# A change to a kernel

A Trainium2 kernel in raw Bass. Each change is traced through the code before it is run; then its result is given, and at the end why.

## The inputs

From the reference program:

~~~python
kernel_name = 'mk_flamingo_gated_d2_seqx_r8_b98d10'
~~~

The reference program's inputs, by name, type and shape:

~~~text
x: float32 [32, 128, 128]
ctx_1024: float32 [32, 128, 128]
g_xattn: float32 [2]
g_ffn: float32 [2]
L0_xattn_Wq: float32 [128, 128]
L0_xattn_bq: float32 [128]
L0_xattn_Wk: float32 [128, 128]
L0_xattn_bk: float32 [128]
L0_xattn_Wv: float32 [128, 128]
L0_xattn_bv: float32 [128]
L0_xattn_Wo: float32 [128, 128]
L0_xattn_bo: float32 [128]
L0_ffn_ln_scale: float32 [128]
L0_ffn_ln_bias: float32 [128]
L0_ffn_attn_w: float32 [128, 128]
L0_ffn_attn_b: float32 [128]
L0_ffn_gate_w: float32 [8, 128]
L0_ffn_w1: float32 [8, 128, 512]
L0_ffn_b1: float32 [8, 512]
L0_ffn_w2: float32 [8, 512, 128]
L0_ffn_b2: float32 [8, 128]
L0_ffn_next_w: float32 [128, 128]
L0_ffn_next_b: float32 [128]
L1_xattn_Wq: float32 [128, 1024]
L1_xattn_Wk: float32 [128, 1024]
L1_xattn_Wv: float32 [128, 1024]
L1_xattn_Wo: float32 [1024, 128]
L1_xattn_bo: float32 [128]
L1_ffn_router_w: float32 [8, 128]
L1_ffn_gate_w: float32 [8, 352, 128]
L1_ffn_up_w: float32 [8, 352, 128]
L1_ffn_down_w: float32 [8, 128, 352]
~~~

## The kernel

This version passes the check below. Parts that the changes do not touch are left out, as marked.

~~~python
from contextlib import ExitStack
import numpy as np
import concourse.bass as bass
from concourse import mybir
ALU = mybir.AluOpType
ACT = mybir.ActivationFunctionType
F32 = mybir.dt.float32
F16 = mybir.dt.float16
BF16 = mybir.dt.bfloat16
I32 = mybir.dt.int32
AX = mybir.AxisListType
P = 128
B = 32
# ... lines 14 to 19 stand in the diff
H0 = 4
I1 = 352
CHUNKS = ((0, 128), (128, 128), (256, 96))
EPS = 1e-5
TILES = B + E - 1
# ... lines 25 to 31 left out
def both_products(nc, out, pairs, start=True, stop=True):
    last = None
    for n, (lhsT, rhs) in enumerate(pairs):
        last = nc.tensor.matmul(out, lhsT, rhs, start=start and n == 0, stop=stop and n == len(pairs) - 1,
                                skip_group_check=True)
# ... lines 37 to 39 left out
def prepare(nc, ctx, normed, raw, A, k):
    def sb(name, shape, dt=F32):
        return ctx.enter_context(nc.sbuf_tensor(name, shape, dt))
    k.x_sb = sb("x_sb", [P, B + AHEAD, ROW])
    k.ctx_sb = sb("ctx_sb", [P, B + 3, P])
    k.cT = sb("cT", [P, 2, B + 2, P], F16)
    k.cT_hi, k.cT_lo = k.cT[:, 0], k.cT[:, 1]
    k.ident = sb("ident", [P, P])
    k.gates = sb("gates", [P, 4])
# ... lines 49 to 54 stand in the diff
    k.bias0 = sb("bias0", [P, 3])
    k.bv0 = sb("bv0", [P, P])
    k.bo = sb("bo", [P, 2, P])
    k.attn_wT = sb("attn_wT", [P, P])
    k.next_wT = sb("next_wT", [P, P])
    k.ffn_cols = sb("ffn_cols", [P, 4])
    k.b1 = sb("b1", [P, E, H0])
    k.b2 = sb("b2", [P, E])
    k.w1 = sb("w1", [P, E, H0 * P])
    k.w2 = sb("w2", [P, E, H0, P])
# ... lines 65 to 70 stand in the diff
    k.up_lo = sb("up_lo", [P, E, I1], F16)
    k.downT = sb("downT", [P, 3, E, P])
    k.routerT = sb("routerT", [P, E])
    k.tile_expert = sb("tile_expert", [1, TILES // TILES_STEP], I32)
    k.tile_row = sb("tile_row", [1, LISTED], I32)
# ... lines 76 to 81 left out
    k.big = raw.enter_context(nc.sbuf_tensor("big", [P, 3, H * HD1], F32))
    k.big_out = raw.enter_context(nc.sbuf_tensor("big_out", [P, 8, P], F32))
    k.gu = raw.enter_context(nc.sbuf_tensor("gu", [P, 2, 3, E, P], F32))
    k.down = k.AM[:, :, :, :].rearrange("p a h n -> p (a h n)").bitcast(F32)[:, 0:E * I1].rearrange("p (e i) -> p e i", e=E)
    k.late_landed = ctx.enter_context(nc.semaphore("late_landed"))
    with ExitStack() as tmp:
        def tb(name, shape, dt=F32):
            return tmp.enter_context(nc.sbuf_tensor(name, shape, dt))
        def sem(name):
            return tmp.enter_context(nc.semaphore(name))
        small = tb("small", [P, 6, P])
        numbers = tb("numbers", [P, B], I32)
        router = tb("router", [E, P])
# ... lines 95 to 102 stand in the diff
                for g, name in enumerate(("g_xattn", "g_ffn")):
                    sp.dma_start(k.gates[:, 2 * g:2 * g + 2], on_all(A[name])).then_inc(g_landed, 16)
                for n, name in enumerate(("L0_xattn_Wq", "L0_xattn_Wk", "L0_xattn_Wv", "L0_xattn_Wo",
                                          "L0_ffn_attn_w", "L0_ffn_next_w")):
                    sp.dma_start(small[:, n, :], A[name]).then_inc(small_landed, 16)
                sp.dma_start(router[:, :], A["L1_ffn_router_w"]).then_inc(small_landed, 16)
                load_tokens(sp, A, k, 0, k.x_landed)
                for n, name in enumerate(("L0_xattn_bq", "L0_xattn_bk")):
                    sp.dma_start(k.bias0[:, n:n + 1], column(A[name])).then_inc(k.x_landed, 16)
# ... lines 112 to 118 stand in the diff
            def _(pool):
                nc.gpsimd.memset(k.ident[:, :], 0.0).then_inc(const_ready, 1)
                nc.gpsimd.iota(numbers[:, :], pattern=[[P, B]], base=0, channel_multiplier=1).then_inc(numbered, 1)
                pool.wait_ge(const_ready, 1)
# ... lines 123 to 137 stand in the diff
                nc.scalar.activation(k.tg[:, :], k.gates[:, :], ACT.Tanh).then_inc(tg_ready, 1)
            @block.tensor
            def _(pe):
                pe.wait_ge(const_ready, 2)
                pe.wait_ge(small_landed, 16 * 7)
                for n in range(6):
                    nc.tensor.transpose(banks[n][:, 0:P], small[:, n, :], k.ident[:, :]).then_inc(moved_ready, 1)
                pe.wait_ge(centred, 3)
                nc.tensor.transpose(banks[6][:, 0:E], router_c[:, :], k.ident[0:E, 0:E]).then_inc(moved_ready, 1)
            @block.vector
# ... lines 148 to 161 stand in the diff
                nc.vector.bn_aggr(router_bn[:, 6:8], router_bn[:, 0:6]).then_inc(centred, 1)
                dve.wait_ge(centred, 2)
                nc.vector.tensor_scalar(router_c[:, :], router[:, :], router_bn[:, 6:7], None, ALU.subtract).then_inc(centred, 1)
                for n in range(3):
                    dve.wait_ge(moved_ready, n + 1)
                    nc.vector.tensor_copy(k.w0T_hi[:, n, :], banks[n][:, 0:P]).then_inc(split_hi, 1)
                for n in range(3):
                    dve.wait_ge(split_hi, n + 1)
                    nc.vector.tensor_tensor(k.w0T_lo[:, n, :], banks[n][:, 0:P], k.w0T_hi[:, n, :], ALU.subtract).then_inc(split_hi, 1)
                dve.wait_ge(moved_ready, 7)
                dve.wait_ge(tg_ready, 1)
                nc.vector.tensor_scalar(k.wo0[:, :], banks[3][:, 0:P], k.tg[:, 0:1], None, ALU.mult).then_inc(split_hi, 1)
                nc.vector.tensor_copy(k.attn_wT[:, :], banks[4][:, 0:P]).then_inc(split_hi, 1)
# ... lines 175 to 181 stand in the diff
    return v.rearrange("(p a) -> p a", a=1)
LOADS = 4
FIRST_LOADS = 16 * (2 + 5)
TOKEN_LOADS = 16 * 2 * (LOADS - 1)
def load_tokens(sp, A, k, n, landed):
    some = slice(n * (B // LOADS), (n + 1) * (B // LOADS))
    sp.dma_start(k.x_sb[:, some, 0:P], A["x"][some].rearrange("b t d -> t b d")).then_inc(landed, 16)
    sp.dma_start(k.ctx_sb[:, some, :], A["ctx_1024"][some].rearrange("b t d -> t b d")).then_inc(landed, 16)
def load_weights(nc, sp, A, k):
    late, ffn0 = 0, 0
    for n, name in enumerate(("L1_xattn_Wq", "L1_xattn_Wk", "L1_xattn_Wv")):
        sp.dma_start(k.big[:, n, :], A[name]).then_inc(k.late_landed, 16)
        late += 16
    sp.dma_start(k.big_out[:, :, :], A["L1_xattn_Wo"].rearrange("(j p) n -> p j n", p=P)).then_inc(k.late_landed, 16)
    for w, name in enumerate(("L1_ffn_gate_w", "L1_ffn_up_w")):
        for c, (c0, rows) in enumerate(CHUNKS):
            sp.dma_start(k.gu[0:rows, w, c, :, :], A[name][:, c0:c0 + rows, :].rearrange("e i h -> i e h")).then_inc(k.late_landed, 16)
            late += 16
    sp.dma_start(k.down, A["L1_ffn_down_w"].rearrange("e h i -> h e i")).then_inc(k.late_landed, 16)
    late += 32
    for n, name in enumerate(("L0_ffn_ln_scale", "L0_ffn_ln_bias", "L0_ffn_attn_b", "L0_ffn_next_b")):
        sp.dma_start(k.ffn_cols[:, n:n + 1], column(A[name])).then_inc(k.ffn0_landed, 16)
        ffn0 += 16
    sp.dma_start(k.w1[:, :, :], A["L0_ffn_w1"].rearrange("e d h -> d e h")).then_inc(k.ffn0_landed, 16)
    sp.dma_start(k.w2[:, :, :, :].rearrange("p e c n -> p (e c) n"),
                 A["L0_ffn_w2"].rearrange("e (c p) n -> p (e c) n", p=P)).then_inc(k.ffn0_landed, 16)
    with nc.allow_non_contiguous_dma(reason="small bias columns"):
        sp.dma_start(k.b1[:, :, :].rearrange("p e c -> p (e c)"),
                     A["L0_ffn_b1"].rearrange("e (c p) -> p (e c)", p=P)).then_inc(k.ffn0_landed, 16)
        sp.dma_start(k.b2[:, :], A["L0_ffn_b2"].rearrange("e p -> p e")).then_inc(k.ffn0_landed, 16)
# ... lines 212 to 215 left out
class Norms:
    def __init__(self, nc, ctx, k):
        def sb(name, shape):
            return ctx.enter_context(nc.sbuf_tensor("n_" + name, shape, F32))
        def sem(name):
# ... lines 221 to 229 left out
        self.primed, self.bn_done, self.stats_ready, self.var_ready, self.rstd_ready, self.once_ready, self.twice_ready = map(
            sem, "primed bn_done stats_ready var_ready rstd_ready once_ready twice_ready".split())
# ... lines 232 to 238 left out
    def statistics(self, dve, g, w, s):
# ... lines 240 to 248 left out
        nc.vector.tensor_scalar(self.var[:, s, :], self.stats[:, s, :, 1], EPS, None, ALU.add).then_inc(self.var_ready, 1)
# ... lines 250 to 258 left out
def prepare_second_layer(nc, k, norms):
    with ExitStack() as ctx:
        def sem(name):
# ... lines 262 to 264 left out
        moved, split_hi, dve_out, act_out = map(sem, "moved split_hi dve_out act_out".split())
# ... lines 266 to 270 left out
        BIG = len(jobs)
# ... lines 272 to 295 left out
        with nc.Block() as block:
# ... lines 297 to 302 left out
            def _(pe):
                pe.wait_ge(k.late_landed, k.late_total)
                for n, (kind, parts, _) in enumerate(jobs):
                    first = max(n - 7, BIG if kind == "m" else 0)
                    if first > 0:
                        if jobs[first - 1][2][0] == "act" or kind == "m":
                            pe.wait_ge(act_out, outs(first, "act"))
                        if jobs[first - 1][2][0] != "act" or kind == "m":
                            pe.wait_ge(dve_out, outs(first, "dve"))
                    at = 0
                    for part in parts:
# ... lines 314 to 317 left out
                        else:
                            last = nc.tensor.matmul(banks[n % 8][:, at:at + P], part[0], part[1], start=True, stop=True)
# ... lines 320 to 322 left out
            def _(act):
                for n, (_, _, target) in enumerate(jobs):
                    if target[0] == "act":
                        act.wait_ge(moved, n + 1)
                        nc.scalar.activation(target[1], source(n), ACT.Copy).then_inc(act_out, 1)
                    elif target[0] != "dve":
                        act.wait_ge(moved, n + 1)
                        nc.scalar.activation(target[1], source(n), ACT.Identity, scale=target[0]).then_inc(split_hi, 1)
            @block.vector
            def _(dve):
# ... lines 333 to 335 left out
                for n, (_, _, target) in enumerate(jobs):
# ... lines 337 to 344 left out
                    elif target[0] != "act":
                        splits += 1
                        dve.wait_ge(split_hi, splits)
                        nc.vector.scalar_tensor_tensor(out=target[2], in0=source(n), scalar=target[0], in1=target[1],
                                                       op0=ALU.mult, op1=ALU.subtract).then_inc(dve_out, 1)
def normalise(nc, pool, stats, x_b, out, work, s, count):
    nc.gpsimd.tensor_tensor(work[:, 0:1], stats[:, 1:2], work[:, 3:4], ALU.add).then_inc(s, 1)
# ... lines 352 to 355 left out
    return nc.gpsimd.tensor_tensor(out, out, work[:, 1:2].broadcast_to([P, P]), ALU.mult)
def first_attention(nc, A, k):
    R = 4
    with ExitStack() as ctx:
        def sb(name, shape, dt=F32):
            return ctx.enter_context(nc.sbuf_tensor("l0_" + name, shape, dt))
        def sem(name):
# ... lines 363 to 369 left out
        bias_row = sb("bias_row", [P, P])
        T_hi = sb("T_hi", [P, P], F16)
        T_lo = sb("T_lo", [P, P], F16)
        qk_hi = sb("qk_hi", [P, 2, P], F16)
        qk_lo = sb("qk_lo", [P, 2, P], F16)
# ... lines 375 to 394 stand in the diff
        with nc.Block() as block:
            @block.sync
            def _(sp):
                for n in range(1, LOADS):
                    load_tokens(sp, A, k, n, tokens_landed)
                k.late_total, k.ffn0_total = load_weights(nc, sp, A, k)
            @block.vector
            def _(dve):
# ... lines 403 to 412 left out
                def transposed_lo(n):
                    dve.wait_ge(T_hi_ready, 2 * n + 2)
                    nc.vector.tensor_tensor(T_lo[:, :], front_bank[:, 0:P], T_hi[:, :], ALU.subtract).then_inc(T_lo_ready, 1)
                    nc.vector.tensor_tensor(row(k.cT_lo, n), front_bank[:, P:2 * P], row(k.cT_hi, n), ALU.subtract).then_inc(T_lo_ready, 1)
                def projected_lo(n):
                    dve.wait_ge(qk_hi_ready, 2 * n + 2)
                    for m in range(2):
                        nc.vector.scalar_tensor_tensor(out=qk_lo[:, m, :], in0=front_bank[:, (2 + m) * P:(3 + m) * P],
                                                       scalar=k.bias0[:, m:m + 1], in1=qk_hi[:, m, :],
                                                       op0=ALU.add, op1=ALU.subtract).then_inc(qk_lo_ready, 1)
                def values(n, w):
# ... lines 424 to 439 stand in the diff
                    nc.vector.reciprocal(inv[:, :], O[:, :, D0]).then_inc(inv_ready, 1)
                    dve.wait_ge(inv_ready, n + 1)
                    nc.vector.tensor_tensor(heads_out[:, :].rearrange("p (h d) -> p h d", h=H), O[:, :, 0:D0],
                                            inv[:, :].rearrange("p (h a) -> p h a", a=1).broadcast_to([P, H, D0]), ALU.mult)\
                        .then_inc(heads_ready, 1)
                def heads_transposed(n):
                    dve.wait_ge(heads_moved, n + 1)
                    nc.vector.tensor_copy(headsT[:, :], misc_bank[:, 2 * P:3 * P]).then_inc(headsT_ready, 1)
                def add_to_x(n):
                    dve.wait_ge(projected, n + 1)
                    dve.wait_ge(bias_added, n + 1)
# ... lines 451 to 458 stand in the diff
                    dve.wait_ge(xn_ready, 2 * n + 4)
                    statistics(n + 3, 1 - w)
                    if not first:
                        heads_transposed(n - 1)
                    for r in range(R):
# ... lines 464 to 466 left out
                        if r == 1 and not first:
                            add_to_x(n - 1)
                for n in range(3):
# ... lines 470 to 473 left out
                    if n == 1:
                        nc.vector.tensor_scalar(bias_row[:, :], k.bo[:, 0, :], k.tg[:, 0:1], None, ALU.mult).then_inc(primed, 1)
                        nc.vector.memset(neg_maxT[:, :], 0.0).then_inc(primed, 1)
                        nc.vector.memset(V[:, :, :, :], 1.0).then_inc(primed, 1)
                transposed_lo(0)
# ... lines 479 to 485 stand in the diff
                step(0, 0, first=True)
                step(1, 1)
                dve.wait_ge(tokens_landed, TOKEN_LOADS)
                with dve.Fori(1, PAIRS) as i:
                    for w in range(2):
# ... lines 491 to 495 left out
            def _(pool):
                pool.wait_ge(primed, 4)
                pool.wait_ge(k.x_landed, FIRST_LOADS)
                def normal(n, w, free=True):
# ... lines 500 to 507 left out
                    nc.gpsimd.tensor_tensor(taker[:, 1:2], taker[:, 0:1], taker[:, 0:1], ALU.add)
                    nc.gpsimd.tensor_tensor(row(k.x_sb, n), row(k.x_sb, n), bias_row[:, :], ALU.add).then_inc(bias_added, 1)
# ... lines 510 to 517 left out
                        normal(2 * i + w + 3, 1 - w)
            @block.scalar
            def _(act):
                act.wait_ge(primed, 4)
                nc.scalar.activation(carrier[:, 2:3], carrier[:, 0:1], ACT.Exp).then_inc(exp_done, R)
                def transposed_hi(n):
                    act.wait_ge(T_moved, n + 1)
                    nc.scalar.activation(T_hi[:, :], front_bank[:, 0:P], ACT.Copy).then_inc(T_hi_ready, 1)
                    nc.scalar.activation(row(k.cT_hi, n), front_bank[:, P:2 * P], ACT.Copy).then_inc(T_hi_ready, 1)
                def projected_hi(n):
                    act.wait_ge(qk_done, n + 1)
# ... lines 529 to 537 stand in the diff
                def sums_out(n):
                    act.wait_ge(pv_done, n + 1)
                    nc.scalar.activation(sums[:, :], sum_bank[:, :], ACT.Copy).then_inc(sums_ready, 1)
                def step(n, w, first=False):
# ... lines 542 to 556 stand in the diff
                step(1, 1)
                with act.Fori(1, PAIRS) as i:
                    for w in range(2):
                        step(2 * i + w, w)
                sums_out(B - 1)
            @block.tensor
            def _(pe):
                def transpose(n, w, first=False):
                    pe.wait_ge(xn_ready, 2 * n + 2)
                    if not first:
                        pe.wait_ge(qk_lo_ready, 2 * n)
                    for m in range(2):
                        last = nc.tensor.transpose(front_bank[:, m * P:m * P + P], xn[:, w, m, :], k.ident[:, :])
                    last.then_inc(T_moved, 1)
                def project(n, first=False):
                    pe.wait_ge(T_lo_ready, 2 * n + 2)
                    for m, (hi, lo) in enumerate(((T_hi[:, :], T_lo[:, :]), (row(k.cT_hi, n), row(k.cT_lo, n)))):
                        last = both_products(nc, front_bank[:, (2 + m) * P:(3 + m) * P],
                                             [(v[:, m, :], t) for v, t in ((k.w0T_hi, hi), (k.w0T_lo, hi), (k.w0T_hi, lo))])
                    last.then_inc(qk_done, 1)
                def project_values(n, first=False):
                    if not first:
                        pe.wait_ge(maxT_ready, n)
                    last = both_products(nc, misc_bank[:, 0:P], [(row(t, n), v[:, 2, :]) for v, t in
                                                                 ((k.w0T_hi, k.cT_hi), (k.w0T_lo, k.cT_hi), (k.w0T_hi, k.cT_lo))])
                    last.then_inc(v_done, 1)
                def stack_up(n, m, done, first=False):
                    if m == 0:
# ... lines 585 to 592 stand in the diff
                    last.then_inc(done, 1)
                def score_by_query(n, w, r):
                    pe.wait_ge(stack_k, n + 1)
                    pe.wait_ge(exp_done, R * n + r + 1)
                    rows = slice(G * r, G * r + G)
                    for j in range(4):
                        last = nc.tensor.matmul(score_bank[r][:, j * P:j * P + P], stack[rows, w, 0, j, :], stack[rows, w, 1, j, :],
                                                start=True, stop=True, tile_position=(G * r, 0))
                    last.then_inc(scored, 1)
                def transpose_maxima(n, back=True):
                    pe.wait_ge(max_ready, R * n + R)
                    pe.wait_ge(V_ready, n + 1)
# ... lines 605 to 620 stand in the diff
                    if r == 0:
                        pe.wait_ge(V_ready, n + 1)
                        if not first:
                            pe.wait_ge(heads_ready, n)
                    for j in range(4):
                        last = nc.tensor.matmul(sum_bank[G * r:G * r + G, j * P:j * P + P], V[:, w, 4 * j + r, :],
                                                probs[:, r, j * P:j * P + P], start=True, stop=True, tile_position=(0, G * r))
                    if r == R - 1:
                        last.then_inc(pv_done, 1)
                def transpose_sums(n):
                    pe.wait_ge(sums_ready, n + 1)
                    for j in range(4):
                        last = nc.tensor.transpose(sum_bank[:, j * P:j * P + P], sums[:, j * P:j * P + P], k.ident[:, :])
                    last.then_inc(sums_moved, 1)
                def transpose_heads(n, values=None):
                    pe.wait_ge(heads_ready, n + 1)
                    if values is not None:
                        pe.wait_ge(V_ready, values + 1)
                    nc.tensor.transpose(misc_bank[:, 2 * P:3 * P], heads_out[:, :], k.ident[:, :]).then_inc(heads_moved, 1)
                def project_heads(n):
                    pe.wait_ge(headsT_ready, n + 1)
                    nc.tensor.matmul(misc_bank[:, 3 * P:4 * P], headsT[:, :], k.wo0[:, :], start=True, stop=True).then_inc(projected, 1)
                def step(n, w, first=False, back=True):
                    transpose(n + 2, w)
                    stack_up(n + 1, 0, q_stacked)
# ... lines 646 to 675 stand in the diff
                step(0, 0, first=True, back=False)
                step(1, 1, back=False)
                with pe.Fori(1, PAIRS) as i:
                    for w in range(2):
                        step(2 * i + w, w)
# ... lines 681 to 683 left out
def first_ffn(nc, k, norms):
    with ExitStack() as ctx:
        def sb(name, shape, dt=F32):
            return ctx.enter_context(nc.sbuf_tensor("f0_" + name, shape, dt))
        def sem(name):
# ... lines 689 to 697 left out
        names = ("primed T_moved T_ready attn_done xa_ready "
                 "hid_done hid_ready eo_done eo_ready next_done outT_ready back_done x_done").split()
        (primed, T_moved, T_ready, attn_done, xa_ready,
         hid_done, hid_ready, eo_done, eo_ready, next_done, outT_ready, back_done, x_done) = map(sem, names)
        with nc.Block() as block:
            @block.vector
            def _(dve):
# ... lines 705 to 707 left out
                def transposed(g, w):
                    dve.wait_ge(T_moved, g + 1)
                    nc.vector.tensor_copy(znT[:, w, 0, :], t_bank[:, 0:2 * P]).then_inc(T_ready, 1)
                    nc.vector.tensor_scalar(znT[:, w, 1, :], t_bank[:, 2 * P:4 * P], k.ffn_cols[:, 0:1], k.ffn_cols[:, 1:2],
                                            ALU.mult, ALU.add).then_inc(T_ready, 1)
                def attended(g, w):
                    dve.wait_ge(T_ready, 2 * g + 1)
                    dve.wait_ge(attn_done, g + 1)
                    nc.vector.scalar_tensor_tensor(out=xaT[:, :], in0=attn_bank[:, 0:2 * P], scalar=k.ffn_cols[:, 2:3],
                                                   in1=znT[:, w, 0, :], op0=ALU.add, op1=ALU.add).then_inc(xa_ready, 1)
                def add_to_x(g):
                    dve.wait_ge(back_done, g + 1)
                    for u in range(2):
                        nc.vector.scalar_tensor_tensor(out=norms.x(2 * g + u), in0=attn_bank[:, (2 + u) * P:(3 + u) * P], scalar=k.tg[:, 2:3],
                                                       in1=norms.x(2 * g + u), op0=ALU.mult, op1=ALU.add).then_inc(x_done, 1)
# ... lines 723 to 751 left out
            def _(act):
# ... lines 753 to 761 left out
                with act.Fori(0, 2) as m:
                    for e in range(E):
                        g = m * E + e
                        act.wait_ge(eo_done, g + 1)
                        nc.scalar.activation(eoT[:, :], eo_bank[:, 0:2 * P], ACT.Identity, bias=k.b2[:, e:e + 1]).then_inc(eo_ready, 1)
                        act.wait_ge(next_done, g + 1)
                        nc.scalar.activation(outT[:, :], next_bank[:, 0:2 * P], ACT.Gelu, bias=k.ffn_cols[:, 3:4]).then_inc(outT_ready, 1)
# ... lines 769 to 808 left out
def second_attention(nc, k):
    Q = 4
    with ExitStack() as ctx:
        def sb(name, shape, dt=F32):
            return ctx.enter_context(nc.sbuf_tensor("l1_" + name, shape, dt))
        def sem(name):
# ... lines 815 to 828 left out
        neg_maxT = sb("neg_maxT", [P, P], BF16)
# ... lines 830 to 838 left out
        first = sb("first", [P, 2])
        onehot = sb("onehot", [P, 2, E], BF16)
        before = sb("before", [P, P], BF16)
# ... lines 842 to 870 left out
        (primed, bn_done, stats_ready, norm_step, xn_ready, bias_added, T_moved, T_hi_ready, T_lo_ready, y_done, Y_hi_ready,
         Y_lo_ready, z_done, Z_ready, scored, max_ready, maxT_moved, maxT_ready, shifted, exp_done, pv_done, inv_ready,
         summed, x_done, consts, ones_ready, rowsT_moved, rowsT_ready, routed, chosen, chose, ranked, placing, slots_ready, scattered,
         tiling, ends_ready, ends_out, filled) = map(sem, names)
# ... lines 875 to 879 left out
        with nc.Block() as block:
            @block.vector
            def _(dve):
# ... lines 883 to 892 left out
                nc.vector.memset(neg_maxT[:, :], 0.0).then_inc(primed, 1)
                nc.vector.memset(Z[:, :, :, P:P + 1], 1.0).then_inc(primed, 1)
                nc.vector.tensor_scalar(bias_row[:, :], k.bo[:, 1, :], k.tg[:, 1:2], None, ALU.mult).then_inc(primed, 1)
# ... lines 896 to 905 left out
                def maxima(n, w, q):
                    dve.wait_ge(scored, Q * n + q + 1)
                    nc.vector.tensor_reduce(neg_max[:, Q * q:Q * q + Q], a_ring(w, q)[:, :].rearrange("p (h n) -> p h n", h=Q),
                                            AX.X, ALU.max, negate=True).then_inc(max_ready, 1)
                def maxima_out(n, w):
                    dve.wait_ge(maxT_moved, n + 1)
                    nc.vector.tensor_copy(neg_maxT[0:H, :], a_ring(w, Q)[0:H, 0:P]).then_inc(maxT_ready, 1)
                def sums(n, w, m):
# ... lines 914 to 919 left out
                    for h, total in enumerate((row(k.x_sb, n), acc[:, w, 0:P])):
                        j = 2 * m + h
                        if m == 0 and h == 1:
                            dve.wait_ge(x_done, n + 1)
                            nc.vector.tensor_scalar(total, O[:, h, 0:P], inv[:, j:j + 1], None, ALU.mult).then_inc(summed, 1)
# ... lines 925 to 927 left out
                        nc.vector.scalar_tensor_tensor(out=total, in0=O[:, h, 0:P], scalar=inv[:, j:j + 1], in1=total,
                                                       op0=ALU.mult, op1=ALU.add).then_inc(summed, 1)
# ... lines 930 to 943 left out
                def choose(j, part):
                    dve.wait_ge(chosen, 4 * j + part + 1)
                    if part == 0:
                        nc.vector.tensor_reduce(best[:, :], logits[:, :, :], AX.X, ALU.max).then_inc(chosen, 1)
                    elif part == 1:
                        nc.vector.tensor_tensor(equal[:, :, :], logits[:, :, :], each(best[:, :]), ALU.is_equal).then_inc(chosen, 1)
                    elif part == 2:
                        nc.vector.tensor_tensor(equal[:, :, :], equal[:, :, :], both(less8[:, :]), ALU.mult).then_inc(chosen, 1)
                def chosen_out(j, part):
                    if part == 0:
                        dve.wait_ge(chosen, 4 * j + 4)
                        nc.vector.tensor_reduce(first[:, :], equal[:, :, :], AX.X, ALU.min).then_inc(chose, 1)
                    else:
                        dve.wait_ge(chose, 2 * j + 1)
                        nc.vector.tensor_tensor(onehot[:, :, :], both(less8[:, :]), each(first[:, :]), ALU.is_equal).then_inc(chose, 1)
# ... lines 959 to 963 left out
                def put(j, part):
                    dve.wait_ge(placing, 5 * j + part + 1)
                    if part == 0:
                        nc.vector.tensor_tensor(place[:, :, :], ranks[:, 0:2, :], both(ends[:, :]), ALU.add).then_inc(placing, 1)
                    elif part == 1:
                        nc.vector.tensor_tensor(place[:, :, :], place[:, :, :], onehot[:, :, :], ALU.mult).then_inc(placing, 1)
                    elif part == 2:
                        nc.vector.tensor_reduce(slot[:, :], place[:, :, :], AX.X, ALU.add).then_inc(placing, 1)
                    elif part == 3:
                        nc.vector.tensor_copy(slot_i[:, :], slot[:, :]).then_inc(slots_ready, 1)
                        nc.vector.tensor_tensor(ends[:, :], ends[:, :], ranks[:, 2, :], ALU.add).then_inc(placing, 1)
# ... lines 975 to 1060 left out
                nc.vector.tensor_scalar(skip[:, :], tiles[:, :], float(-P), float(REGION), ALU.mult, ALU.add).then_inc(ends_ready, 1)
# ... lines 1062 to 1068 left out
                nc.vector.tensor_tensor(skipped[:, :, :], passed[:, :, :], over_tiles(skip[:, :]), ALU.mult).then_inc(ends_ready, 1)
                then(nc.vector.tensor_reduce(owner[:, :], passed[:, :, :], AX.X, ALU.add))
                dve.wait_ge(ends_ready, 3)
                nc.vector.tensor_reduce(offset[:, :], skipped[:, :, :], AX.X, ALU.add).then_inc(ends_ready, 1)
# ... lines 1073 to 1076 left out
                nc.vector.scalar_tensor_tensor(out=k.tile_row[:, :], in0=tile_no[:, :, 0], scalar=float(P), in1=offset[:, :],
                                               op0=ALU.mult, op1=ALU.add).then_inc(ends_ready, 1)
# ... lines 1079 to 1083 left out
            def _(sp):
                sp.wait_ge(ends_out, PAIRS - 1)
# ... lines 1086 to 1090 left out
                sp.wait_ge(filled, 16 * E)
            @block.gpsimd
            def _(pool):
# ... lines 1094 to 1100 left out
                def bias(n, column):
                    take(column, xn_ready, n + 1)
                    nc.gpsimd.tensor_tensor(row(k.x_sb, n), row(k.x_sb, n), bias_row[:, :], ALU.add).then_inc(bias_added, 1)
# ... lines 1104 to 1130 left out
                nc.gpsimd.affine_select(out=before[:, :], in_=before[:, :], compare_op=ALU.is_gt, fill=0.0, base=0,
                                        pattern=[[1, P]], channel_multiplier=-1).then_inc(ones_ready, 1)
# ... lines 1133 to 1175 left out
            def _(pe):
# ... lines 1177 to 1213 left out
                def score_by_key(n, w, q):
                    out = b_bank[q % 2]
                    if q == 0:
                        pe.wait_ge(maxT_ready, n + 1)
                    pe.wait_ge(exp_done, Q * n + q + 1)
                    for h in range(Q):
                        nc.tensor.matmul(out[:, h * P:h * P + P], k.pick_head[:, Q * q + h, :], neg_maxT[:, :],
                                         start=h == 0, stop=False, skip_group_check=True)
                    last = both_products(nc, out[:, :], [(row(c, n), y[:, w, Q * q:Q * q + Q, :].rearrange("p h n -> p (h n)"))
                                                         for c, y in ((k.cT_hi, Y_hi), (k.cT_hi, Y_lo), (k.cT_lo, Y_hi))], start=False)
                    last.then_inc(shifted, 1)
# ... lines 1225 to 1237 left out
                def weigh(n, w, m, route=None):
                    if m % 2 == 0:
                        pe.wait_ge(exp_done, Q * n + m // 2 + 3)
                    pe.wait_ge(summed, 16 * n + 2 * m + 2)
                    if route is not None:
                        if w == 0 and m < 2:
                            route_transpose(route, m)
                        elif w == 0 and m == 2:
                            route_logits(route)
                        elif w == 1 and m == 0:
                            route_ranks(route)
                    for h in range(2):
                        last = nc.tensor.matmul(pv_bank[m % 2][:, h * (P + 1):(h + 1) * (P + 1)], probs[:, 2 * m + h, :],
                                                Z[:, w, 2 * m + h, :], start=True, stop=True)
                    last.then_inc(pv_done, 1)
# ... lines 1253 to 1288 left out
def second_ffn(nc, k, out):
    U = TILES_STEP
    STEPS = TILES // U
    with ExitStack() as ctx:
        def sb(name, shape, dt=F32):
            return ctx.enter_context(nc.sbuf_tensor("f1_" + name, shape, dt))
        def sem(name):
# ... lines 1296 to 1498 left out
~~~

## The check

Each version is built for the chip and then run in the instruction-level simulator with its race detector on. The run must end, and the outputs must be finite and agree with the reference within bounds. A version can fail by a data race, a semaphore race, a deadlock, NaN or inf, wrong values, a read of memory that it has not written, or a refusal by the build. The simulator fills memory that was never written with NaN and refuses most reads of bytes that still belong to an earlier tile.

## Change 1, to the kernel above

~~~diff
--- before.py
+++ after.py
@@ -14,6 +14,8 @@
 PAIRS = B // 2
 H = 16
 D0 = P // H
+MAX_ROW = 3 * D0
+MAX_SCALE = 64.0
 G = 32
 HD1 = 64
 E = 8
@@ -49,6 +51,7 @@
     k.tg = sb("tg", [P, 4])
     k.pick_head = sb("pick_head", [P, H, P], BF16)
     k.stack_sel = sb("stack_sel", [P, 4, H, 4, D0], F16)
+    k.scale_row = sb("scale_row", [P, 1])
     k.w0T_hi = sb("w0T_hi", [P, 3, P], F16)
     k.w0T_lo = sb("w0T_lo", [P, 3, P], F16)
     k.wo0 = sb("wo0", [P, P])
@@ -65,6 +68,7 @@
     k.AM = sb("AM", [P, 4, H, P], F16)
     k.A_hi, k.A_lo = k.AM[:, 0], k.AM[:, 1]
     k.M_hi, k.M_lo = k.AM[:, 2], k.AM[:, 3]
+    k.max_sel = k.AM[:, 3, 0:4, :]
     k.gate_hi = sb("gate_hi", [P, E, I1], F16)
     k.gate_lo = sb("gate_lo", [P, E, I1], F16)
     k.up_hi = sb("up_hi", [P, E, I1], F16)
@@ -95,8 +99,8 @@
         router_c = tb("router_c", [E, P])
         router_bn = tb("router_bn", [E, 8])
         banks = [tmp.enter_context(nc.psum_tensor(f"setup_bank{n}", [P, 512], F32)) for n in range(7)]
-        names = "small_landed g_landed tg_ready zeroed const_ready moved_ready split_hi numbered centred".split()
-        small_landed, g_landed, tg_ready, zeroed, const_ready, moved_ready, split_hi, numbered, centred = map(sem, names)
+        names = "small_landed g_landed tg_ready zeroed const_ready moved_ready split_hi numbered centred scaled".split()
+        small_landed, g_landed, tg_ready, zeroed, const_ready, moved_ready, split_hi, numbered, centred, scaled = map(sem, names)
         with nc.Block() as block:
             @block.sync
             def _(sp):
@@ -112,7 +116,7 @@
                 sp.dma_start(k.bv0[:, :], on_all(A["L0_xattn_bv"])).then_inc(k.x_landed, 16)
                 for n, name in enumerate(("L0_xattn_bo", "L1_xattn_bo")):
                     sp.dma_start(k.bo[:, n, :], on_all(A[name])).then_inc(k.x_landed, 16)
-                sp.wait_ge(zeroed, 8)
+                sp.wait_ge(zeroed, 9)
                 sp.dma_start(k.expert_rows[E * REGION:, :].rearrange("(j p) w -> p j w", p=P),
                              k.empty_row[:, :].rearrange("p (a w) -> p a w", a=1).broadcast_to([P, LISTED - B, ROW])).then_inc(k.rows_cleared, 16)
             @block.gpsimd
@@ -123,15 +127,19 @@
                 nc.gpsimd.affine_select(out=k.ident[:, :], in_=k.ident[:, :], compare_op=ALU.not_equal, fill=1.0,
                                         base=0, pattern=[[-1, P]], channel_multiplier=1).then_inc(const_ready, 1)
                 pool.wait_ge(zeroed, 2)
-                for n, copies in enumerate((slice(0, 4, 2), slice(1, 4, 2), slice(0, 2), slice(2, 4))):
+                for n, copies in enumerate((slice(0, 3, 2), slice(1, 2), slice(0, 2), slice(2, 3))):
                     part = k.stack_sel[:, n, :, copies, :]
                     nc.gpsimd.affine_select(out=part, in_=part, compare_op=ALU.not_equal, fill=1.0, base=0,
-                                            pattern=[[-D0, H], [0, 2], [-1, D0]], channel_multiplier=1)\
+                                            pattern=[[-D0, H], [0, part.shape[2]], [-1, D0]], channel_multiplier=1)\
                         .then_inc(const_ready, 1)
+                pool.wait_ge(zeroed, 3)
+                part = k.max_sel[:, :, MAX_ROW:P:G]
+                nc.gpsimd.affine_select(out=part, in_=part, compare_op=ALU.not_equal, fill=1.0, base=0,
+                                        pattern=[[-1, 4], [-4, 4]], channel_multiplier=1).then_inc(const_ready, 1)
                 nc.gpsimd.affine_select(out=k.pick_head[:, :, :], in_=k.pick_head[:, :, :], compare_op=ALU.not_equal,
                                         fill=1.0, base=0, pattern=[[-1, H], [0, P]], channel_multiplier=1)\
                     .then_inc(const_ready, 1)
-                pool.wait_ge(const_ready, 7)
+                pool.wait_ge(const_ready, 8)
             @block.scalar
             def _(act):
                 act.wait_ge(g_landed, 32)
@@ -148,14 +156,19 @@
             def _(dve):
                 nc.vector.memset(k.stack_sel[:, :, :, :, :], 0.0).then_inc(zeroed, 1)
                 nc.vector.memset(k.pick_head[:, :, :], 0.0).then_inc(zeroed, 1)
+                nc.vector.memset(k.max_sel[:, :, :], 0.0).then_inc(zeroed, 1)
                 nc.vector.memset(k.x_sb[:, B:B + AHEAD, :], 0.0).then_inc(zeroed, 1)
                 nc.vector.memset(k.x_sb[:, 0:B, P:ROW], 0.0).then_inc(zeroed, 1)
                 nc.vector.memset(k.empty_row[:, 0:P], 0.0).then_inc(zeroed, 1)
                 nc.vector.memset(k.empty_row[:, P:ROW], float(B * P)).then_inc(zeroed, 1)
                 nc.vector.memset(k.ctx_sb[:, B:B + 3, :], 0.0).then_inc(zeroed, 1)
                 dve.wait_ge(numbered, 1)
-                dve.wait_ge(zeroed, 7)
+                dve.wait_ge(zeroed, 8)
                 nc.vector.tensor_copy(k.x_sb[:, 0:B, P], numbers[:, :]).then_inc(zeroed, 1)
+                dve.wait_ge(const_ready, 2)
+                nc.vector.tensor_reduce(k.scale_row[:, :], k.ident[:, MAX_ROW:P:G], AX.X, ALU.add).then_inc(scaled, 1)
+                dve.wait_ge(scaled, 1)
+                nc.vector.tensor_scalar(k.scale_row[:, :], k.scale_row[:, :], MAX_SCALE, None, ALU.mult).then_inc(scaled, 1)
                 dve.wait_ge(small_landed, 16 * 7)
                 nc.vector.bn_stats(router_bn[:, 0:6], router[:, :]).then_inc(centred, 1)
                 dve.wait_ge(centred, 1)
@@ -175,7 +188,8 @@
                 nc.vector.tensor_copy(k.next_wT[:, :], banks[5][:, 0:P]).then_inc(split_hi, 1)
                 nc.vector.tensor_copy(k.routerT[:, :], banks[6][:, 0:E]).then_inc(split_hi, 1)
                 dve.wait_ge(split_hi, 10)
-                dve.wait_ge(zeroed, 8)
+                dve.wait_ge(scaled, 2)
+                dve.wait_ge(zeroed, 9)
 def on_all(v):
     return v.rearrange("(a n) -> a n", a=1).broadcast_to([P, v.shape[0]])
 def column(v):
@@ -375,20 +389,19 @@
         stack = sb("stack", [P, 2, 2, 4, P], F16)
         V = sb("V", [P, 2, H, G])
         neg_max = sb("neg_max", [P, H])
-        neg_maxT = sb("neg_maxT", [P, P], BF16)
+        neg_maxT = sb("neg_maxT", [P, P], F16)
         probs = k.downT[:, 0:2].rearrange("p c e n -> p (c e n)").rearrange("p (r n) -> p r n", r=R)
         sums = k.downT[:, 2].rearrange("p e n -> p (e n)")[:, 0:4 * P]
+        heads_out, headsT = k.downT[:, 2, 4], k.downT[:, 2, 5]
         inv = sb("inv", [P, H])
-        heads_out = sb("heads_out", [P, P])
-        headsT = sb("headsT", [P, P])
         score_bank = [ctx.enter_context(nc.psum_tensor(f"l0_score{n}", [P, 512], F32)) for n in range(R)]
         front_bank, stack_bank, misc_bank, sum_bank = (
             ctx.enter_context(nc.psum_tensor(f"l0_{name}", [P, 512], F32)) for name in ("front", "stack_bank", "misc", "sum_bank"))
         names = ("primed bn_done stats_ready norm_step xn_ready bias_added T_moved T_hi_ready T_lo_ready qk_done qk_hi_ready "
-                 "qk_lo_ready v_done V_ready q_stacked k_stacked stack_q stack_k scored max_ready maxT_moved maxT_ready shifted "
+                 "qk_lo_ready v_done V_ready q_stacked k_stacked stack_q stack_k scored max_ready maxT_moved maxT_ready max_stacked max_added shifted "
                  "exp_done pv_done sums_ready sums_moved inv_ready heads_ready heads_moved headsT_ready projected x_done tokens_landed").split()
         (primed, bn_done, stats_ready, norm_step, xn_ready, bias_added, T_moved, T_hi_ready, T_lo_ready, qk_done, qk_hi_ready,
-         qk_lo_ready, v_done, V_ready, q_stacked, k_stacked, stack_q, stack_k, scored, max_ready, maxT_moved, maxT_ready, shifted,
+         qk_lo_ready, v_done, V_ready, q_stacked, k_stacked, stack_q, stack_k, scored, max_ready, maxT_moved, maxT_ready, max_stacked, max_added, shifted,
          exp_done, pv_done, sums_ready, sums_moved, inv_ready, heads_ready, heads_moved, headsT_ready, projected, x_done, tokens_landed) = map(sem, names)
         def row(t, n):
             return t[:, bass.ds(n, 1), 0:P].rearrange("p a n -> p (a n)")
@@ -424,16 +437,17 @@
                     dve.wait_ge(v_done, n + 1)
                     nc.vector.tensor_tensor(V[:, w, :, 0:D0], misc_bank[:, 0:P].rearrange("p (h d) -> p h d", h=H),
                                             k.bv0[:, :].rearrange("p (h d) -> p h d", h=H), ALU.add).then_inc(V_ready, 1)
-                def stacked_q(n, w):
-                    dve.wait_ge(q_stacked, n + 1)
-                    nc.vector.tensor_copy(stack[:, w, 0].rearrange("p j n -> p (j n)"), stack_bank[:, :]).then_inc(stack_q, 1)
+                def add_maxima(n, w):
+                    dve.wait_ge(max_stacked, n + 1)
+                    q = stack[:, w, 0].rearrange("p j n -> p (j n)")
+                    nc.vector.tensor_tensor(q, stack_bank[:, :], q, ALU.add).then_inc(max_added, 1)
                 def maxima(n, r):
                     dve.wait_ge(scored, R * n + r + 1)
                     nc.vector.tensor_reduce(neg_max[:, 4 * r:4 * r + 4], score_bank[r][:, :].rearrange("p (j n) -> p j n", j=4),
                                             AX.X, ALU.max, negate=True).then_inc(max_ready, 1)
                 def maxima_out(n):
                     dve.wait_ge(maxT_moved, n + 1)
-                    nc.vector.tensor_copy(neg_maxT[0:H, :], misc_bank[0:H, P:2 * P]).then_inc(maxT_ready, 1)
+                    nc.vector.tensor_scalar(neg_maxT[0:H, :], misc_bank[0:H, P:2 * P], 1 / MAX_SCALE, None, ALU.mult).then_inc(maxT_ready, 1)
                 def divide(n):
                     O = sum_bank[:, :].rearrange("p (h g) -> p h g", g=G)
                     dve.wait_ge(sums_moved, n + 1)
@@ -451,8 +465,8 @@
                     nc.vector.tensor_tensor(row(k.x_sb, n), misc_bank[:, 3 * P:4 * P], row(k.x_sb, n), ALU.add).then_inc(x_done, 1)
                 def step(n, w, first=False):
                     maxima_out(n)
-                    stacked_q(n + 1, 1 - w)
                     transposed_lo(n + 2)
+                    add_maxima(n, w)
                     if not first:
                         divide(n - 1)
                     values(n + 1, 1 - w)
@@ -479,7 +493,6 @@
                 projected_lo(0)
                 values(0, 0)
                 transposed_lo(1)
-                stacked_q(0, 0)
                 projected_lo(1)
                 for r in range(R):
                     maxima(0, r)
@@ -529,9 +542,13 @@
                     for m in range(2):
                         nc.scalar.activation(qk_hi[:, m, :], front_bank[:, (2 + m) * P:(3 + m) * P], ACT.Identity,
                                              bias=k.bias0[:, m:m + 1]).then_inc(qk_hi_ready, 1)
+                def stacked_q(n, w):
+                    act.wait_ge(q_stacked, n + 1)
+                    nc.scalar.activation(stack[:, w, 0].rearrange("p j n -> p (j n)"), stack_bank[:, :], ACT.Copy).then_inc(stack_q, 1)
                 def stacked_k(n, w):
                     act.wait_ge(k_stacked, n + 1)
-                    nc.scalar.activation(stack[:, w, 1].rearrange("p j n -> p (j n)"), stack_bank[:, :], ACT.Copy).then_inc(stack_k, 1)
+                    nc.scalar.activation(stack[:, w, 1].rearrange("p j n -> p (j n)"), stack_bank[:, :], ACT.Identity,
+                                         bias=k.scale_row[:, 0:1]).then_inc(stack_k, 1)
                 def exponentials(n, r):
                     act.wait_ge(shifted, R * n + r + 1)
                     nc.scalar.activation(probs[:, r, :], score_bank[r][:, :], ACT.Exp, scale=float(D0) ** -0.5).then_inc(exp_done, 1)
@@ -542,15 +559,15 @@
                     if not first:
                         sums_out(n - 1)
                     transposed_hi(n + 2)
-                    exponentials(n, 0)
+                    stacked_q(n + 1, 1 - w)
+                    projected_hi(n + 2)
                     stacked_k(n + 1, 1 - w)
-                    exponentials(n, 1)
-                    projected_hi(n + 2)
-                    exponentials(n, 2)
-                    exponentials(n, 3)
+                    for r in range(R):
+                        exponentials(n, r)
                 transposed_hi(0)
                 projected_hi(0)
                 transposed_hi(1)
+                stacked_q(0, 0)
                 stacked_k(0, 0)
                 projected_hi(1)
                 step(0, 0, first=True)
@@ -585,8 +602,10 @@
                         pe.wait_ge(qk_lo_ready, 2 * n + 2)
                         if not first:
                             pe.wait_ge(stack_k, n)
+                    elif first:
+                        pe.wait_ge(stack_q, n + 1)
                     else:
-                        pe.wait_ge(stack_q, n + 1)
+                        pe.wait_ge(max_added, n)
                     for j in range(4):
                         sel = [k.stack_sel[:, 2 * m + part, 4 * j:4 * j + 4].rearrange("p h c d -> p (h c d)") for part in range(2)]
                         last = both_products(nc, stack_bank[:, j * P:j * P + P], [(sel[0], qk_hi[:, m, :]), (sel[1], qk_lo[:, m, :])])
@@ -605,16 +624,19 @@
                     if back:
                         pe.wait_ge(x_done, n - 1)
                     nc.tensor.transpose(misc_bank[0:H, P:2 * P], neg_max[:, :], k.ident[:, :]).then_inc(maxT_moved, 1)
+                def stack_maxima(n):
+                    pe.wait_ge(maxT_ready, n + 1)
+                    pe.wait_ge(stack_q, n + 2)
+                    for j in range(4):
+                        last = nc.tensor.matmul(stack_bank[:, j * P:j * P + P], k.max_sel[:, j, :], neg_maxT[:, :], start=True, stop=True)
+                    last.then_inc(max_stacked, 1)
                 def score_by_key(n, w, r):
                     if r == 0:
-                        pe.wait_ge(maxT_ready, n + 1)
+                        pe.wait_ge(max_added, n + 1)
                     rows = slice(G * r, G * r + G)
                     for j in range(4):
-                        nc.tensor.matmul(score_bank[r][:, j * P:j * P + P], k.pick_head[:, 4 * r + j, :], neg_maxT[:, :],
-                                         start=j == 0, stop=False, skip_group_check=True)
-                    for j in range(4):
                         last = nc.tensor.matmul(score_bank[r][:, j * P:j * P + P], stack[rows, w, 1, j, :], stack[rows, w, 0, j, :],
-                                                start=False, stop=j == 3, tile_position=(G * r, 0), skip_group_check=True)
+                                                start=True, stop=True, tile_position=(G * r, 0))
                     last.then_inc(shifted, 1)
                 def weigh(n, w, r, first=False):
                     pe.wait_ge(exp_done, R * n + r + R + 1)
@@ -646,30 +668,32 @@
                     transpose_maxima(n, back)
                     if not first:
                         transpose_sums(n - 1)
+                    stack_maxima(n)
+                    project_values(n + 1)
+                    project(n + 2)
+                    stack_up(n + 1, 1, k_stacked)
                     score_by_key(n, w, 0)
-                    project_values(n + 1)
-                    stack_up(n + 1, 1, k_stacked)
                     score_by_key(n, w, 1)
-                    project(n + 2)
-                    score_by_key(n, w, 2)
                     if not first:
                         transpose_heads(n - 1, n + 1)
+                    score_by_key(n, w, 2)
+                    score_by_key(n, w, 3)
                     score_by_query(n + 1, 1 - w, 0)
-                    score_by_key(n, w, 3)
                     if not first:
                         project_heads(n - 1)
                     score_by_query(n + 1, 1 - w, 1)
+                    weigh(n, w, 0, first)
                     score_by_query(n + 1, 1 - w, 2)
-                    weigh(n, w, 0, first)
+                    weigh(n, w, 1)
                     score_by_query(n + 1, 1 - w, 3)
-                    for r in range(1, R):
-                        weigh(n, w, r)
+                    weigh(n, w, 2)
+                    weigh(n, w, 3)
                 transpose(0, 0, first=True)
                 project(0)
                 project_values(0, first=True)
                 transpose(1, 1)
                 stack_up(0, 0, q_stacked, first=True)
-                stack_up(0, 1, k_stacked)
+                stack_up(0, 1, k_stacked, first=True)
                 project(1)
                 for r in range(R):
                     score_by_query(0, 0, r)
~~~

### Trace

1. Hunks, in order.
 - Constants: `MAX_ROW` = 3*8 = 24, `MAX_SCALE` = 64.
 - `scale_row` [P,1] is new, and `max_sel` is a view of `AM[:, 3, 0:4, :]`.
 - Setup adds the semaphore `scaled`, and SP waits for `zeroed` 9.
 - Pool selects now fill copies 0,2 / 1 / 0,1 / 2, and `max_sel` gets its own select. The last wait is `const_ready` 8.
 - DVE clears `max_sel`, waits for `zeroed` 8 and builds `scale_row`. Its end waits are `scaled` 2 and `zeroed` 9.
 - First attention: `neg_maxT` becomes F16. `heads_out` and `headsT` move into `downT[:, 2, 4]` and `[:, 2, 5]`. `max_stacked` and `max_added` are new.
 - DVE loses `stacked_q` and gains `add_maxima`; `maxima_out` scales by 1/64.
 - ACT gains `stacked_q`, biases `stacked_k`, and runs `projected_hi(n + 2)` before `stacked_k(n + 1)`.
 - PE: `stack_up` waits change, `stack_maxima` is new, `score_by_key` drops the `pick_head` matmuls, and `project(n + 2)` moves before `stack_up(n + 1, 1, k_stacked)`.

2. Do the setup counts agree? `zeroed` goes stack_sel 1, pick_head 2, max_sel 3, two x_sb 5, two empty_row 7, ctx_sb 8, number copy 9. The waits 2, 3, 8 and 9 fit. `const_ready` goes memset 1, identity 2, four selects 6, max_sel 7, pick_head 8. The wait for 8 fits.

3. Does `max_sel` collide with the `k.down` load, which aliases `AM`? `k.down` covers 8*352*4 = 11264 bytes. `AM[:, 3]` starts at 3*16*128*2 = 12288 and `max_sel` takes 1024 bytes from there. They are disjoint. `sums` takes e slots 0 to 3 of `downT[:, 2]`, and `probs` takes `downT[:, 0:2]`, so slots 4 and 5 are free for the heads.

4. Is the new arithmetic right? q holds hi, lo, hi, 0 and k holds hi, hi, lo, 64 in row 24 of each group of 32. `scale_row` sums identity columns 24, 56, 88, 120, giving 1 at those partitions and then 64. The in-place multiply waits for `scaled` 1. `max_sel` is 1 where p = j + 4r, at column 24 + 32r. `neg_max` column 4r + j belongs to bank r, block j, so the maximum reaches its own head. The score gains 64 * (neg_max/64). fp16 rounding is common to all keys of a query and cancels in the division. The dropped lo*lo product is tiny. For `score_by_query`, q's row 24 is zero because `stacked_q` rewrites the whole slot first.

5. Are the new operands legal? `add_maxima` has one PSUM input and an SBUF fp16 output, within VectorE's one-PSUM-input rule. The ACT bias is an fp32 [P,1] SBUF column. The `stack_maxima` operands are both fp16, with rows 16 to 127 of `neg_maxT` zeroed by the priming memset. Each output block is 128 fp32 columns in one bank. Nothing to refuse here.

6. Is `stack_bank` handed over properly? Step 0: `stack_up(1, 0)` raises `q_stacked` to 2, and ACT `stacked_q(1, 1)` reads it and raises `stack_q` to 2. `stack_maxima(0)` waits for `stack_q` 2. DVE adds on `max_stacked` 1 and raises `max_added` to 1. `stack_up(1, 1)` waits for `max_added` 1, and ACT `stacked_k(1, 1)` reads next. `stack_up(2, 0)` waits for `stack_k` 2. Every write to this bank is closed off by its last reader.

7. Could ACT's `stacked_q(n + 1, 1 - w)` overwrite a slot that PE still reads? Its old reader is `score_by_key(n - 1)`. ACT waited on `shifted` for all four r in `exponentials(n - 1, r)` beforehand, so this closes. The DVE write in `add_maxima(n, w)` follows `max_stacked`, which PE raises after `score_by_query(n)`. The Trainium skill states that matmuls complete in program order, so those reads are finished.

8. Does the new order leave `qk_hi` protected? The buffer is `sb("qk_hi", [P, 2, P], F16)`. Its middle index is m (query or key), so there is only one generation. ACT writes it in `projected_hi(n)`, whose only wait is `act.wait_ge(qk_done, n + 1)`. PE reads it in `stack_up`, through `(sel[0], qk_hi[:, m, :])`.

9. Step 0 by hand. In the prologue `project(1)` filled `front_bank` and ACT wrote `qk_hi` for token 1. PE in step 0 runs `transpose(2)`, `stack_up(1, 0)`, `transpose_maxima(0)`, `stack_maxima(0)`, `project_values(1)`, `project(2)` raising `qk_done` to 3, then `stack_up(1, 1, k_stacked)` reading `qk_hi[:, 1, :]` of token 1. ACT runs `transposed_hi(2)`, `stacked_q(1, 1)`, then `projected_hi(2)`, which passes at `qk_done` 3 and writes `qk_hi[:, 0, :]` and `qk_hi[:, 1, :]` of token 2. Only afterwards comes `stacked_k(1, 1)` with its wait for `k_stacked` 2.

10. Does something else order these two accesses? The completion of `stack_up(1, 1)` is published by `k_stacked`, which ACT waits on after its write. The last PE increment ACT has seen is `qk_done` 3, from a matmul issued before the reads. In the other direction, `stack_up(1, 1)` waits only for `max_added` 1, which follows no event of `projected_hi(2)`. Before the change both guards existed: PE issued `stack_up(n + 1, 1)` before `project(n + 2)`, and ACT ran `stacked_k(n + 1)` before `projected_hi(n + 2)`. Both are gone. The engines are independent processors synchronised only by semaphores, as the Trainium skill's architecture page says, so the read and write of `qk_hi[:, 1, :]` are unordered.

11. Does it recur? In a middle trip, n = 10, `projected_hi(12)` needs `qk_done` 13, and `stack_up(11, 1)` comes after that increment. In the last, n = 31, the padded tokens follow the same pattern. The prologue is clean: `stack_up(0, 1)` precedes `project(1)`, and ACT's `stacked_k(0, 0)` precedes `projected_hi(1)`. `qk_lo[:, 1, :]` would be exposed too if DVE's `projected_lo(n + 2)` followed on nothing but `qk_hi_ready`; its place in the step is in left-out lines, and the finding does not need it.

12. Is there a cycle that would stop the run earlier? `stack_maxima(0)` needs `maxT_ready` 1 and `stack_q` 2. Both come from events PE issued earlier in the step. DVE `transposed_lo(2)` before `add_maxima(0)` needs `T_hi_ready`, which ACT raises before `stacked_q`. `project(2)` needs `T_lo_ready` 6, raised before `add_maxima(0)`. No cycle appears. `score_by_query(1, r)` waits for `exponentials(0, r)`, after `score_by_key(0, r)`, so the `score_bank` reuse holds.

13. Weighing: layout, counts, aliasing and bank handovers hold. The unordered pair on `qk_hi[:, 1, :]` exists on every schedule from step 0. Wrong values are a possible consequence, depending on timing, but the race detector should meet the missing order first. The forecast is a data race between ACT `projected_hi(n + 2)` and PE `stack_up(n + 1, 1)`.

Verdict before the run: it fails with a data race (chance of passing: 4 in 100).

### Result

The version failed with a data race.

~~~text
RaceCondition: Single-core race (core 0)
WRITE(l0_qk_hi) without proper synchronization with prior op READ(l0_qk_hi) which is PE instruction #89, but this WRITE is only synchronized with PE instructions through #82.
Prior Instruction I-900 :  PE Matmult out=[dt.float32@l0_stack_bank_set+384:[[512, 128], [1, 128]]] in=[dt.float16@l0_qk_hi_set+128:[[256, 128], [1, 128]], dt.float16@stack_sel_set+1408:[[2048, 128], [1, 128]]] start_tensor_calc=True stop_tensor_calc=False tile_size=(128, 128) tile_position=(0, 0) 
Current Instruction I-669 : ACT Activation out=[dt.float16@l0_qk_hi_set+128:[[256, 128], [1, 128]]] in=[dt.float32@l0_front_set+384:[[512, 128], [1, 128]], dt.float32@bias0_set+1:[[3, 128], [1, 1]], 1, 0] func=ActivationFunctionType.Identity  update:S[l0_qk_hi_ready]++1
~~~

## Trying a fix

Steps 8 to 10 found this fault. The WRITE is ACT `projected_hi`, filling `qk_hi[:, 1, :]` (offset 128) from `front_bank` column 384. PE instruction #89 is the `stack_up(n + 1, 1, k_stacked)` read, and `qk_done` carries ACT only through #82.

~~~diff
--- before.py
+++ after.py
@@ -671,6 +671,6 @@
                     stack_maxima(n)
                     project_values(n + 1)
+                    stack_up(n + 1, 1, k_stacked)
                     project(n + 2)
-                    stack_up(n + 1, 1, k_stacked)
                     score_by_key(n, w, 0)
                     score_by_key(n, w, 1)
~~~

With `stack_up(n + 1, 1, k_stacked)` issued first, `qk_done` n + 3 is raised after its reads, so `projected_hi(n + 2)` follows them, and so does any `qk_lo` write that waits on `qk_hi_ready`. `stack_up` still needs only `max_added`, reached without `project(n + 2)`, so no cycle appears. No count or buffer changes. The remaining risk is a second fault behind the first, in the left-out lines or the moved head buffers, and a pass is likely. Chance of passing: 86 in 100.

The patched version passed the check.

The pass confirms that the order `stack_up(n + 1, 1, k_stacked)`, then `project(n + 2)`, cures the fault, in the simulator and not on a chip. `qk_done` again covers the key reads, and no cycle appeared. The patch gives up only the place of `project(n + 2)` ahead of `stack_up(n + 1, 1, k_stacked)`. The call still stands before every `score_by_key(n, w, r)`, where the kernel above had it after `score_by_key(n, w, 1)`. The new ACT order is kept. Putting `stacked_k(n + 1, 1 - w)` ahead of `projected_hi(n + 2)` on ACT is another place to mend, not run.

## Why change 1 failed

The deciding rule is in the Trainium skill's architecture overview: engines run in parallel and are ordered only by semaphores. Before the change the old PE order put the key reads of `stack_up(n + 1, 1, k_stacked)` ahead of the `qk_done` increment that `projected_hi(n + 2)` waits for, and ACT's wait on `k_stacked` stood ahead of the whole `projected_hi(n + 2)`. Either guard was enough. A chip is exposed too; token 1's key stacking could read token 2's values (not run).

The trace in hindsight. Steps 8 to 10 decided it, and they hold. The message confirms the pair, the m = 1 half and step 0. Step 11's remark on `qk_lo` rested on the left-out place of `projected_lo` in the DVE step. In the patched version any such exposure is closed wherever the call stands: `projected_lo(n + 2)` waits for `qk_hi_ready` 2n + 6, which ACT raises only after `qk_done` n + 3, now behind the key reads of `stack_up(n + 1, 1, k_stacked)`. The pass also supports steps 2 to 7 and 12 on counts, aliasing, selectors, bank handovers and the absence of a cycle, in the simulator.

To carry over. When a software-pipelined step moves the producer of the next token ahead of the last reader of the present one on either engine, check for each half of a single-generation buffer that the overwriting engine has already waited on a semaphore increment that is ordered after that half's last read.
